# A change to a kernel

A Trainium2 kernel in raw Bass. Each change is traced through the code before it is run; then its result is given, and at the end why.

## The inputs

From the reference program:

~~~python
kernel_name = 'mk_xattn_seq_d1_seqx_r2_432b35'
~~~

The reference program's inputs, by name, type and shape:

~~~text
x: float32 [16, 256, 512]
ctx_1024: float32 [16, 256, 512]
fside_BxSx2_0: float32 [16, 256, 2]
fside_BxS2x2_0: float32 [16, 256, 2]
mask_BxS2_bf1: bool [16, 256]
L0_xattn_q_norm_g: float32 [512]
L0_xattn_q_norm_b: float32 [512]
L0_xattn_kv_norm_g: float32 [512]
L0_xattn_kv_norm_b: float32 [512]
L0_xattn_in_proj_w: float32 [1536, 512]
L0_xattn_in_proj_b: float32 [1536]
L0_xattn_out_proj_w: float32 [512, 512]
L0_xattn_out_proj_b: float32 [512]
L0_xattn_spatial_scale: float32 [16]
L0_xattn_spatial_offset: float32 [16]
L0_xattn_mlp_norm_g: float32 [512]
L0_xattn_mlp_norm_b: float32 [512]
L0_xattn_mlp_w1: float32 [2048, 512]
L0_xattn_mlp_b1: float32 [2048]
L0_xattn_mlp_w2: float32 [512, 2048]
L0_xattn_mlp_b2: float32 [512]
~~~

## The kernel

This version passes the check below. Parts that the changes do not touch are left out, as marked.

~~~python
from contextlib import ExitStack
import concourse.bass as bass
from concourse import mybir
F32 = mybir.dt.float32
F32R = mybir.dt.float32r
BF16 = mybir.dt.bfloat16
F16 = mybir.dt.float16
U8 = mybir.dt.uint8
ALU = mybir.AluOpType
ACT = mybir.ActivationFunctionType
P = 128
LN_EPS = 1e-05
P_SCALE = 2.0 ** 14
HI, LO = 0, 1
PASSES = ((HI, HI), (HI, LO), (LO, HI))
PV_PASSES = ((0, 0), (0, 1), (0, 2), (1, 0), (1, 1))
class Signal:
    def __init__(self, sem, step=1):
        self.sem, self.step, self.count = sem, step, 0
class Queue:
    def __init__(self):
        self.ops, self.seen = [], {}
    def wait(self, *marks):
        for mark in marks:
            if mark is None:
                continue
            signal, value = mark
            if self.seen.get(id(signal), 0) < value:
                self.seen[id(signal)] = value
                self.ops.append(lambda e, s=signal.sem, v=value: e.wait_ge(s, v))
    def do(self, make, signal=None):
        if signal is None:
            self.ops.append(make)
            return None
        signal.count += signal.step
        self.ops.append(lambda e, s=signal: make(e).then_inc(s.sem, s.step))
        return signal, signal.count
# ... lines 38 to 40 left out
def build_block(nc, x, ctx, tok_xy, q_xy, mask, w_qkv, w_o, w_1, w_2, cols, b_o, b_2, sp_scale, sp_offset, out, x1_dram):
    B, L, D = x.shape
    T = ctx.shape[1]
    H = sp_scale.shape[1]
    HD = D // H
    FF = w_1.shape[1]
    KT = D // P
    LC, TC = L // P, T // P
    HG, HPG = H // 4, 4
    MT = FF // P
    N_ITEMS = B * H
    GROUP_TOK = 512
    N_GROUPS = B * L // GROUP_TOK
    GT = GROUP_TOK // P
# ... lines 55 to 57 left out
    with es:
        ARENA = 16512
        top = [ARENA]
        def sb(name, shape, dt, at=None):
            size = mybir.dt.size(dt)
            for s in shape[1:]:
                size *= s
            off = top[0] if at is None else at
            if at is None:
                top[0] += (size + 31) // 32 * 32
                assert top[0] <= 229344, (name, top[0])
            return nc.alloc_sbuf_tensor_at(name, shape, dt, offset=off)
# ... lines 70 to 72 left out
        offset_sb = sb("offset", [P, H], F32)
        q_neg = sb("q_neg", [P, B * LC * 2], F32)
        gq = sb("gq", [P, KT], F32)
        bias_qkv = sb("bias_qkv", [P, 12], F32)
        bias_1 = sb("bias_1", [P, MT], F32)
        neg_half = sb("neg_half", [P, 4], F32)
        stats = sb("stats", [P, 4, 6], F32)
        mean_var = sb("mean_var", [P, 4, 2], F32)
# ... lines 81 to 96 stand in the diff
        x1_t = sb("x1_t", [P, 2, D], F32)
# ... lines 98 to 104 stand in the diff
        PT_RING = 6
        pT = sb("pT", [P, PT_RING, 2, TC * L], F16)
        top[0] = phase1
        w_1_sb = sb("w_1_sb", [P, 2, KT, FF], F32R)
        w_2_sb = sb("w_2_sb", [P, 2, MT, D], F32R)
        hT = sb("hT", [P, 2, 2, KT, GROUP_TOK], F32R)
        hid = sb("hid", [P, 3, 2, GROUP_TOK], F32R)
# ... lines 112 to 119 stand in the diff
        ps_s = [bank("ps_s0"), bank("ps_s1")]
        ps_pt = [bank("ps_pt0"), bank("ps_pt1")]
        ps_pv = bank("ps_pv")
        ps_tr = bank("ps_tr")
        ps_qk = bank("ps_qk")
        ps_vo = bank("ps_vo")
        def sig(name, step=1):
            return Signal(es.enter_context(nc.semaphore(name)), step)
        def dsig(name):
            return sig(name, 16)
        pe, act, dve, pool, sp = Queue(), Queue(), Queue(), Queue(), Queue()
        s_cols, s_small, s_bo = dsig("s_cols"), dsig("s_small"), dsig("s_bo")
        cols_in = sp.do(lambda e: e.dma_start(cols_sb[:], cols), s_cols)
        small_in = None
        for dst, src in ((scale_neg[:], sp_scale.to_broadcast([P, H])), (offset_sb[:], sp_offset.to_broadcast([P, H])),
                         (q_neg[:], q_xy)):
            small_in = sp.do(lambda e, d=dst, s=src: e.dma_start(d, s), s_small)
        G_Q, B_Q, G_KV, B_KV, B_IN, G_M, B_M, B_1 = 0, 4, 8, 12, 16, 28, 32, 36
        s_id, s_cst = sig("s_id"), sig("s_cst")
        pool.wait(pool.do(lambda e: e.memset(ident[:], 0.0), s_id))
# ... lines 140 to 146 stand in the diff
        dve.do(lambda e: e.tensor_scalar(scale_neg[:], scale_neg[:], -1.0, None, ALU.mult), s_cst)
        gq_done = dve.do(lambda e: e.tensor_scalar(gq[:], cols_sb[:, G_Q:G_Q + KT], SCORE_SCALE, None, ALU.mult), s_cst)
        consts_done = dve.do(lambda e: e.tensor_scalar(q_neg[:], q_neg[:], -1.0, None, ALU.mult), s_cst)
        s_w = [dsig("s_w0"), dsig("s_w1")]
        s_w_hi, s_w_lo, s_bmm, s_bcol = sig("s_w_hi"), sig("s_w_lo"), sig("s_bmm"), sig("s_bcol")
        stages = (raw[:], soft[:, 0:4, :, :].rearrange("p a b c -> p a (b c)"))
        w_lo_done = {}
# ... lines 154 to 158 left out
        for sec in range(4):
            stage = stages[sec % 2]
            src = w_o if sec == 3 else w_qkv[:, sec * D:(sec + 1) * D]
            sp.wait(w_lo_done.get(sec - 2), bmm_done if sec >= 2 else None)
            w_in = sp.do(lambda e, d=stage, s=src.rearrange("(k p) n -> p k n", p=P): e.dma_start(d, s), s_w[sec % 2])
            if sec < 3:
                b_ln = B_Q if sec == 0 else B_KV
                pe.wait(w_in, cols_in)
                for m in range(KT):
                    for k in range(KT):
                        mm = lambda e, m=m, k=k, sec=sec, st=stage, b=b_ln: e.matmul(
                            ps_tr[:, sec * KT + m:sec * KT + m + 1], st[:, k, m * P:(m + 1) * P],
                            cols_sb[:, b + k:b + k + 1], start=(k == 0), stop=(k == KT - 1))
                        last = pe.do(mm, s_bmm if (m, k) == (KT - 1, KT - 1) else None)
                bmm_done = last
            act.wait(w_in, gq_done)
            dve.wait(w_in)
            for k in range(KT):
                hi, lo = weight_parts(sec, k)
                g = {0: gq[:, k:k + 1], 3: 1.0}.get(sec, cols_sb[:, G_KV + k:G_KV + k + 1])
                hi_done = act.do(lambda e, o=hi, i=stage[:, k, :], g=g: e.activation(o, i, ACT.Copy, scale=g), s_w_hi)
                dve.wait(hi_done, gq_done)
# ... lines 181 to 187 stand in the diff
        s_raw = [dsig(f"s_raw{i}") for i in range(4)]
        s_st, s_ag, s_ve, s_rs, s_ap = sig("s_st"), sig("s_ag"), sig("s_ve"), sig("s_rs"), sig("s_ap")
# ... lines 190 to 201 stand in the diff
        def got(*key):
            if key not in done and (key[0] in FIRST_USE or any(i < 0 for i in key[1:])):
                return None
# ... lines 205 to 215 stand in the diff
                tok_rows[:], tok_xy[b:b + 1].to_broadcast([P, 2, T])), s_xy)
# ... lines 217 to 234 stand in the diff
            for k in range(KT):
                tr = lambda e, i=i, k=k: e.transpose(ps_tr[:, k * P:(k + 1) * P], raw[:, i, k * P:(k + 1) * P], ident[:])
                last = pe.do(tr, s_xtr if k == KT - 1 else None)
            done["xtr", b, i] = last
        def x_parts(b, i):
            ring, which, tok = b % 2, i // 2, (i % 2) * P
            src = ps_tr[:].rearrange("p (k t) -> p k t", k=KT)
            hi = xT[:, ring, which, HI, :, tok:tok + P]
            lo = xT[:, ring, which, LO, :, tok:tok + P]
            act.wait(got("xtr", b, i), got("qk", 4 * (b - 2) + 3, 1), got("vproj", b - 2, 1))
            hi_done = act.do(lambda e, o=hi, s=src: e.activation(o, s, ACT.Copy), s_xhi)
            dve.wait(hi_done)
            done["xlo", b, i] = done["xlo_last",] = dve.do(lambda e, o=lo, s=src, h=hi: e.tensor_tensor(
                o, s, h.bitcast(F32), ALU.subtract), s_xlo)
        def qk_steps(G, which):
            b, hg = divmod(G, HG)
            ring = b % 2
            steps = []
            for k in range(KT):
                for wp, xp in PASSES:
# ... lines 255 to 292 stand in the diff
            m1 = dve.do(lambda e: e.tensor_scalar(row, src, 0.0, -3.0e38, ALU.is_equal, ALU.mult), s_mrow)
            done["mrow_conv", b] = m1
            dve.wait(m1)
            done["mrow", b] = dve.do(lambda e: e.tensor_scalar(row, row, 3.0e38, None, ALU.mult), s_mrow)
        def v_steps(b, tt):
            ring = b % 2
            steps = []
            for k in range(KT):
                for xp, wp in PASSES:
                    first, last = (k, xp, wp) == (0, 0, 0), (k, xp, wp) == (KT - 1,) + PASSES[-1]
                    mm = lambda e, k=k, wp=wp, xp=xp, f=first, l=last: e.matmul(
                        ps_vo[:], xT[:, ring, 1, xp, k, tt * P:(tt + 1) * P], w_qkv_sb[:, wp, k, 2 * D:3 * D], start=f, stop=l)
                    def step(mm=mm, f=first, l=last):
                        if f:
                            pe.wait(got("xlo", b, 3), got("vo_free"), w_lo_done[2])
                        r = pe.do(mm, s_v if l else None)
                        if l:
                            done["vproj", b, tt] = r
                    steps.append(step)
            return steps
        def v_split(b, tt):
# ... lines 314 to 338 stand in the diff
            act.wait(got("d2max", b))
            done["dist", b] = act.do(lambda e: e.activation(d, d, ACT.Sqrt), s_dist)
        def bias_tile(i):
            b, h = divmod(i, H)
            pool.wait(got("dist", b), got("t", i - SOFT_RING), consts_done, *(stage_free if i < SOFT_RING else ()))
            done["bias", i] = pool.do(lambda e: e.tensor_scalar(
# ... lines 345 to 355 stand in the diff
            dve.wait(got("score", i), got("bias", i), got("exp", i - SOFT_RING))
            for lc in range(LC):
                done["max", i] = done["max", i, lc] = dve.do(lambda e, lc=lc: e.tensor_tensor_reduce(
                    soft[:, i % SOFT_RING, lc, :], ps_s[i % 2][:, lc * T:(lc + 1) * T], soft[:, i % SOFT_RING, lc, :], -1.0, 3.0e38,
                    ALU.add, ALU.min, neg_max[:, i % SOFT_RING, lc:lc + 1]), s_max)
        def exps(i):
            act.wait(got("inv", i - SOFT_RING))
            for lc in range(LC):
                act.wait(got("max", i, lc))
                done["exp", i] = act.do(lambda e, lc=lc: e.activation(
                    soft[:, i % SOFT_RING, lc, :], soft[:, i % SOFT_RING, lc, :], ACT.Exp, scale=-1.0, bias=neg_max[:, i % SOFT_RING, lc:lc + 1],
                    accum_out=row_sum[:, i % SOFT_RING, lc:lc + 1]), s_exp)
        def inverse(i):
            dve.wait(got("exp", i), got("norm", i - SOFT_RING))
            done["inv", i] = dve.do(lambda e: e.reciprocal(row_inv[:, i % SOFT_RING, :], row_sum[:, i % SOFT_RING, :]), s_inv)
        def normalise(i):
            pool.wait(got("inv", i))
            for lc in range(LC):
                done["norm", i] = pool.do(lambda e, lc=lc: e.tensor_scalar(
                    soft[:, i % SOFT_RING, lc, :], soft[:, i % SOFT_RING, lc, :], row_inv[:, i % SOFT_RING, lc:lc + 1], P_SCALE, ALU.mult, ALU.mult), s_norm)
        def p_transpose(i):
            pe.wait(got("norm", i), got("ptlo", i - 2))
            for tc in range(TC):
                for lc in range(LC):
                    tr = lambda e, tc=tc, lc=lc: e.transpose(
                        ps_pt[i % 2][:, tc * L + lc * P:tc * L + (lc + 1) * P], soft[:, i % SOFT_RING, lc, tc * P:(tc + 1) * P], ident[:])
                    r = pe.do(tr, s_t if (tc, lc) == (TC - 1, LC - 1) else None)
            done["t", i] = r
        def p_parts(i):
            hi, lo = pT[:, i % PT_RING, 0, :], pT[:, i % PT_RING, 1, :]
            act.wait(got("t", i), got("pv", (i - PT_RING) // 4) if i >= PT_RING else None)
            hi_done = act.do(lambda e: e.activation(hi, ps_pt[i % 2][:], ACT.Copy), s_pthi)
# ... lines 388 to 406 stand in the diff
            done["y", G] = dve.do(lambda e: e.tensor_scalar(
                attn_y[:], ps_pv[:, 0:L], 1.0 / P_SCALE, bias_qkv[:, 2 * KT + hg:2 * KT + hg + 1], ALU.mult, ALU.add), s_y)
        def attn_parts(G):
            b, hg = divmod(G, HG)
            hi, lo = attnT[:, b % 2, HI, hg, :], attnT[:, b % 2, LO, hg, :]
            act.wait(got("y", G), got("oproj", b - 2, 1))
            hi_done = act.do(lambda e: e.activation(hi, attn_y[:], ACT.Copy), s_ahi)
            pool.wait(hi_done)
            done["alo", G] = pool.do(lambda e: e.tensor_tensor(lo, attn_y[:], hi.bitcast(F32), ALU.subtract), s_alo)
        def o_steps(b, tt):
            steps = []
            for k in range(KT):
                for ap_, wp in PASSES:
                    first, last = (k, ap_, wp) == (0, 0, 0), (k, ap_, wp) == (KT - 1,) + PASSES[-1]
                    mm = lambda e, k=k, wp=wp, ap_=ap_, f=first, l=last: e.matmul(
                        ps_vo[:], attnT[:, b % 2, ap_, k, tt * P:(tt + 1) * P], w_o_sb[:, wp, k, :], start=f, stop=l)
                    def step(mm=mm, f=first, l=last):
                        if f:
                            pe.wait(got("alo", 4 * b + 3), got("vo_free"), w_lo_done[3])
                        r = pe.do(mm, s_o if l else None)
                        if l:
# ... lines 428 to 564 stand in the diff
        s_b2 = dsig("s_b2")
# ... lines 566 to 571 stand in the diff
        ps_acc = [ps_s[0], ps_s[1], ps_pt[0], ps_pt[1]]
        ps_m1 = [ps_pv, ps_qk]
        ps_b1 = ps_vo
# ... lines 575 to 580 stand in the diff
            sp.wait(got("w1lo", m - 4), got("b1m", m - 4), got("w2lo", m - 4))
            done["w1in", m] = sp.do(lambda e: e.dma_start(
                w_stage[:, r, :].rearrange("p (k n) -> p k n", k=KT),
                w_1[:, m * P:(m + 1) * P].rearrange("(k p) n -> p k n", p=P)), s_w1[r])
            done["w2in", m] = sp.do(lambda e: e.dma_start(w_stage[:, 4 + r, :], w_2[m * P:(m + 1) * P, :]), s_w2[r])
        def weight_tile(m):
            r = m % 4
            pe.wait(got("w1in", m), got("b1", m - 1))
            for k in range(KT):
                mm = lambda e, k=k: e.matmul(ps_b1[:, m:m + 1], w_stage[:, r, k * P:(k + 1) * P],
# ... lines 591 to 593 left out
            for k in range(KT):
                hi = w_1_sb[:, HI, k, m * P:(m + 1) * P]
# ... lines 596 to 603 left out
            done["b1", m] = dve.do(lambda e: e.tensor_tensor(bias_1[:, m:m + 1], ps_b1[:, m:m + 1],
                                                             cols_sb[:, B_1 + m:B_1 + m + 1], ALU.add), s_b1)
            pool.wait(w2hi)
            done["w2lo", m] = pool.do(lambda e: e.tensor_tensor(w_2_sb[:, LO, m, :], w_stage[:, 4 + r, :],
                                                                w_2_sb[:, HI, m, :].bitcast(F32), ALU.subtract), s_w2lo)
        def g_load(g):
# ... lines 610 to 617 stand in the diff
        def g_rstd(g):
            dve.wait(got("gag", g))
            ve = dve.do(lambda e: e.tensor_scalar(var_eps[:], mean_var[:, :, 1], LN_EPS, None, ALU.add), s_gve)
            pool.wait(ve)
            done["grs", g] = pool.do(lambda e: e.tensor_tensor(rstd[:], var_eps[:], neg_half[:], ALU.pow), s_grs)
        def g_apply(g, i):
            prev = (g, i - 2) if i >= 2 else (g - 1, i + 2)
            dve.wait(got("grs", g), got("gtr", *prev))
            done["gap", g, i] = dve.do(lambda e: e.tensor_scalar(
                x1_n[:, i % 2, :], x1_g[:, g % 2, i, :], mean_var[:, i, 0:1], rstd[:, i:i + 1], ALU.subtract, ALU.mult), s_gap)
            pool.wait(got("gap", g, i), b2_in)
            done["xb", g, i] = pool.do(lambda e: e.tensor_tensor(x1_g[:, g % 2, i, :], x1_g[:, g % 2, i, :], b_2_sb[:], ALU.add), s_xb)
        def g_transpose(g, i):
            pe.wait(got("gap", g, i), got("glo_last"))
# ... lines 632 to 634 left out
            src = ps_tr[:].rearrange("p (k t) -> p k t", k=KT)
            hi, lo = [hT[:, g % 2, part, :, i * P:(i + 1) * P] for part in (HI, LO)]
            act.wait(got("gtr", g, i), got("m1", (g - 2) * MT + MT - 1),
                     *((got("w2lo", MT - 1), got("w1lo", MT - 1), got("b1m", MT - 1)) if g == 1 else ()))
            hi_done = act.do(lambda e: e.activation(hi, src, ACT.Copy), s_ghi)
            dve.wait(hi_done)
            done["glo", g, i] = done["glo_last",] = dve.do(lambda e: e.tensor_tensor(lo, src, hi.bitcast(F32), ALU.subtract), s_glo)
        def mlp_up(s):
            g, m = divmod(s, MT)
            pe.wait(got("glo", g, GT - 1), got("w1lo", m), got("gelu", s - 2))
# ... lines 645 to 658 left out
        def mlp_down(s):
            g, m = divmod(s, MT)
            pe.wait(got("hlo", s), got("w2lo", m))
            for i in range(GT):
                if m == 0:
                    pe.wait(got("out", g - 1, i))
                for hp, wp in PASSES:
                    mm = lambda e, i=i, hp=hp, wp=wp: e.matmul(
# ... lines 667 to 669 left out
                if m == MT - 1:
                    dve.wait(got("m2", s), got("xb", g, i))
                    done["out", g, i] = dve.do(lambda e, i=i: e.tensor_tensor(
                        x1_g[:, g % 2, i, :], ps_acc[i][:], x1_g[:, g % 2, i, :], ALU.add), s_out)
                    sp.wait(got("out", g, i))
                    done["gst", g, i] = sp.do(lambda e, i=i: e.dma_start(out_rows[g * GT + i], x1_g[:, g % 2, i, :]), s_st2[g % 2 * 4 + i])
        g_load(0)
# ... lines 677 to 682 stand in the diff
            g_apply(0, i)
            g_transpose(0, i)
        for m in range(2):
            weight_tile(m)
            load_weights(m + 4)
        for s in range(N_GROUPS * MT + 1):
            g, m = divmod(s, MT)
# ... lines 690 to 694 left out
                        weight_tile(w)
                    if w + 4 < MT:
                        load_weights(w + 4)
            if s >= 1:
                mlp_down(s - 1)
# ... lines 700 to 705 stand in the diff
                    g_rstd(g + 1)
                if m in (9, 10):
                    g_apply(g + 1, m - 9)
                if 11 <= m < 15:
                    g_transpose(g + 1, m - 11)
                    if m < 13:
                        g_apply(g + 1, m - 9)
        for i in range(GT):
            for g in (N_GROUPS - 2, N_GROUPS - 1):
                sp.wait(got("gst", g, i))
# ... lines 716 to 721 left out
def kernel(**inputs):
# ... lines 723 to 727 left out
    B, L, D = x.shape
# ... lines 729 to 749 left out
    for name, v in lay.items():
        arrays[f"in_{name}"] = np.ascontiguousarray(v)
        aps.append(nc.dram_tensor(f"in_{name}", v.shape, mybir.dt.from_np(v.dtype), kind="ExternalInput").ap())
# ... lines 753 to 756 left out
~~~

## The check

Each version is built for the chip and then run in the instruction-level simulator with its race detector on. The run must end, and the outputs must be finite and agree with the reference within bounds. A version can fail by a data race, a semaphore race, a deadlock, NaN or inf, wrong values, a read of memory that it has not written, or a refusal by the build. The simulator fills memory that was never written with NaN and refuses most reads of bytes that still belong to an earlier tile.

## Change 1, to the kernel above

~~~diff
--- before.py
+++ after.py
@@ -81,16 +81,17 @@
         var_eps = sb("var_eps", [P, 4], F32)
         rstd = sb("rstd", [P, 4], F32)
         phase1 = top[0]
-        b_o_sb = sb("b_o", [P, D], F32)
-        SOFT_RING = 5
+        SOFT_RING = 6
         row_stats = sb("row_stats", [P, 3, SOFT_RING, LC], F32)
         neg_max, row_sum, row_inv = [row_stats[:, i, :, :] for i in range(3)]
         w_qkv_sb = sb("w_qkv_sb", [P, 2, KT, 3 * D], F32R)
         w_o_sb = sb("w_o_sb", [P, 2, KT, D], F32R)
         xT = sb("xT", [P, 2, 2, 2, KT, L], F32R)
-        stack = sb("stack", [P, 4, 2, HPG, L], F32R)
-        qk_parts = sb("qk_parts", [P, 2, 2, L], F32R)
+        STACK_RING = 3
+        stack = sb("stack", [P, STACK_RING, HPG, 2, L], F32R)
+        qk_parts = sb("qk_parts", [P, 3, 2, L], F32R)
         v_parts = sb("v_parts", [P, 2, TC, 3, D], BF16)
+        v_rest = sb("v_rest", [P, D], F32)
         attnT = sb("attnT", [P, 2, 2, HG, L], F32R)
         attn_y = sb("attn_y", [P, L], F32)
         raw = sb("raw", [P, 4, D], F32)
@@ -98,7 +99,6 @@
         dist = sb("dist", [P, 2, LC, T], F32)
         tok_rows = sb("tok_rows", [P, 2, T], F32)
         sq = sb("sq", [P, LC, T], F32)
-        v_rest = sq[:].rearrange("p a b -> p (a b)")
         mask_u8 = sb("mask_u8", [P, T], U8)
         mask_row = sb("mask_row", [P, T], F32)
         soft = sb("soft", [P, SOFT_RING, LC, T], F32)
@@ -112,8 +112,8 @@
         gelu = sb("gelu", [P, 2, GROUP_TOK], F32)
         x1_g = sb("x1_g", [P, 2, GT, D], F32)
         x1_n = sb("x1_n", [P, 2, D], F32)
+        b_o_sb = sb("b_o", [P, D], F32)
         b_2_sb = sb("b_2", [P, D], F32)
-        hT1_at = phase1 + 2 * 2 * 4 * KT * FF // 1 * 0
         w_stage = sb("w_stage", [P, 8, D], F32, at=phase1 + (2 * KT * FF + 2 * MT * D + 2 * KT * GROUP_TOK) * 4)
         def bank(name):
             return es.enter_context(nc.psum_tensor(name, [P, 512], F32))
@@ -140,7 +140,7 @@
         ident_done = pool.do(lambda e: e.affine_select(out=ident[:], in_=ident[:], compare_op=ALU.not_equal, fill=1.0,
                                                        base=0, pattern=[[-1, P]], channel_multiplier=1), s_id)
         pool.wait(ident_done)
-        ones_done = pool.do(lambda e: e.memset(stack[96:97, :, 0, :, :].bitcast(F32), 1.0), s_id)
+        ones_done = pool.do(lambda e: e.memset(stack[96:97, :, :, 0, :].bitcast(F32), 1.0), s_id)
         pool.wait(ones_done)
         half_done = pool.do(lambda e: e.memset(neg_half[:], -0.5), s_id)
         dve.wait(cols_in, small_in)
@@ -181,7 +181,6 @@
                 w_lo_done[sec] = dve.do(lambda e, o=lo, i=stage[:, k, :], g=g, h=hi: e.scalar_tensor_tensor(
                     out=o, in0=i, scalar=g, in1=h.bitcast(F32), op0=ALU.mult, op1=ALU.subtract), s_w_lo)
         stage_free = (w_lo_done[3], w_lo_done[2], bmm_done)
-        bo_in = sp.do(lambda e: e.dma_start(b_o_sb[:], b_o.to_broadcast([P, D])), s_bo)
         dve.wait(bmm_done)
         dve.wait(dve.do(lambda e: e.tensor_tensor(bias_qkv[:], ps_tr[:, 0:12], cols_sb[:, B_IN:B_IN + 12], ALU.add), s_bcol))
         bcol_done = dve.do(lambda e: e.tensor_scalar(bias_qkv[:, 0:KT], bias_qkv[:, 0:KT], SCORE_SCALE, None, ALU.mult), s_bcol)
@@ -190,12 +189,12 @@
         s_xtr, s_xhi, s_xlo = sig("s_xtr"), sig("s_xhi"), sig("s_xlo")
         s_qk, s_qkhi, s_qklo = sig("s_qk"), sig("s_qkhi"), sig("s_qklo")
         s_stack = [dsig(f"s_stack{i}") for i in range(4)]
-        s_v, s_va, s_vr, s_vb, s_vr2, s_vc = [sig(n) for n in ("s_v", "s_va", "s_vr", "s_vb", "s_vr2", "s_vc")]
+        s_v, s_va, s_vr, s_vb, s_vc = [sig(n) for n in ("s_v", "s_va", "s_vr", "s_vb", "s_vc")]
         s_xy, s_sq, s_d2, s_dist = dsig("s_xy"), sig("s_sq"), sig("s_d2"), sig("s_dist")
         s_mu, s_mrow = dsig("s_mu"), sig("s_mrow")
         s_bias, s_score, s_max, s_exp, s_inv, s_norm = [sig(n) for n in ("s_bias", "s_score", "s_max", "s_exp", "s_inv", "s_norm")]
         s_t, s_pthi, s_ptlo, s_pv, s_y, s_ahi, s_alo = [sig(n) for n in ("s_t", "s_pthi", "s_ptlo", "s_pv", "s_y", "s_ahi", "s_alo")]
-        s_o, s_res, s_resb, s_x1 = sig("s_o"), [dsig("s_res0"), dsig("s_res1")], sig("s_resb"), sig("s_x1")
+        s_o, s_res, s_x1 = sig("s_o"), [dsig("s_res0"), dsig("s_res1")], sig("s_x1")
         s_x1st = [dsig("s_x1st0"), dsig("s_x1st1")]
         done = {}
         FIRST_USE = ("xlo_last", "qklo_last", "vo_free", "vc_last", "glo_last")
@@ -205,11 +204,10 @@
             return done[key]
         x_rows = x.rearrange("b (c p) d -> (b c) p d", p=P)
         c_rows = ctx.rearrange("b (c p) d -> (b c) p d", p=P)
-        def load_inputs(b):
-            for i in range(4):
-                src = (x_rows if i < 2 else c_rows)[b * 2 + i % 2]
-                sp.wait(got("xtr", b - 1, i), *(stage_free if b == 0 else ()))
-                done["raw", b, i] = sp.do(lambda e, i=i, s=src: e.dma_start(raw[:, i, :], s), s_raw[i])
+        def load_tile(b, i):
+            src = (x_rows if i < 2 else c_rows)[b * 2 + i % 2]
+            sp.wait(got("xtr", b - 1, i), *(stage_free if b == 0 else ()))
+            done["raw", b, i] = sp.do(lambda e: e.dma_start(raw[:, i, :], src), s_raw[i])
         def load_geometry(b):
             sp.wait(got("sq", b - 1))
             done["xy", b] = sp.do(lambda e, b=b: e.dma_start(
@@ -217,18 +215,19 @@
             sp.wait(got("mrow_conv", b - 1))
             done["mask", b] = sp.do(lambda e, b=b: e.dma_start(mask_u8[96:97, :], mask[b:b + 1, :]), s_mu)
         def norm_stats(b, i):
-            dve.wait(got("raw", b, i), got("ap", b - 1, 3))
-            st = dve.do(lambda e, i=i: e.bn_stats(stats[:, i, :], raw[:, i, :]), s_st)
+            dve.wait(got("raw", b, i), got("ap", b - 1, i), got("rstd", b - 1, i // 2))
+            st = dve.do(lambda e: e.bn_stats(stats[:, i, :], raw[:, i, :]), s_st)
             dve.wait(st)
-            done["ag", b] = dve.do(lambda e, i=i: e.bn_aggr(mean_var[:, i, :], stats[:, i, :]), s_ag)
-        def norm_rstd(b):
-            dve.wait(got("ag", b))
-            ve = dve.do(lambda e: e.tensor_scalar(var_eps[:], mean_var[:, :, 1], LN_EPS, None, ALU.add), s_ve)
-            pool.wait(ve, half_done)
-            done["rstd", b] = pool.do(lambda e: e.tensor_tensor(rstd[:], var_eps[:], neg_half[:], ALU.pow), s_rs)
+            done["ag", b, i] = dve.do(lambda e: e.bn_aggr(mean_var[:, i, :], stats[:, i, :]), s_ag)
+        def norm_rstd(b, which):
+            pair = slice(2 * which, 2 * which + 2)
+            dve.wait(got("ag", b, 2 * which + 1), got("rstd", b - 1, which))
+            ve = dve.do(lambda e: e.tensor_scalar(var_eps[:, pair], mean_var[:, pair, 1], LN_EPS, None, ALU.add), s_ve)
+            pool.wait(ve, half_done, got("ap", b - 1, 2 * which + 1))
+            done["rstd", b, which] = pool.do(lambda e: e.tensor_tensor(rstd[:, pair], var_eps[:, pair], neg_half[:, pair], ALU.pow), s_rs)
         def norm_apply(b, i):
-            dve.wait(got("rstd", b))
-            done["ap", b, i] = dve.do(lambda e, i=i: e.tensor_scalar(
+            dve.wait(got("rstd", b, i // 2))
+            done["ap", b, i] = dve.do(lambda e: e.tensor_scalar(
                 raw[:, i, :], raw[:, i, :], mean_var[:, i, 0:1], rstd[:, i:i + 1], ALU.subtract, ALU.mult), s_ap)
         def x_transpose(b, i):
             pe.wait(got("ap", b, i), got("xlo_last"), ident_done, bcol_done)
@@ -255,38 +254,38 @@
                     first, last = (k, wp, xp) == (0, 0, 0), (k, wp, xp) == (KT - 1,) + PASSES[-1]
                     col = which * D + hg * P
                     mm = lambda e, k=k, wp=wp, xp=xp, f=first, l=last, c=col: e.matmul(
-                        ps_qk[:, 0:L], w_qkv_sb[:, wp, k, c:c + P], xT[:, ring, which, xp, k, :], start=f, stop=l)
+                        ps_qk[:, which * L:(which + 1) * L], w_qkv_sb[:, wp, k, c:c + P], xT[:, ring, which, xp, k, :], start=f, stop=l)
                     def step(mm=mm, f=first, l=last):
                         if f:
-                            pe.wait(got("xlo", b, 2 * which + 1), got("qklo_last"), w_lo_done[which])
+                            pe.wait(got("xlo", b, 2 * which + 1), got("qklo_last"), w_lo_done[1])
                         r = pe.do(mm, s_qk if l else None)
                         if l:
                             done["qk", G, which] = r
                     steps.append(step)
             return steps
-        def qk_split(G, which):
-            b, hg = divmod(G, HG)
-            hi, lo = qk_parts[:, which, HI, :], qk_parts[:, which, LO, :]
-            col = bias_qkv[:, which * KT + hg:which * KT + hg + 1]
-            act.wait(got("qk", G, which), got("stack", G - 1), bcol_done)
-            hi_done = act.do(lambda e, o=hi, c=col: e.activation(o, ps_qk[:, 0:L], ACT.Identity, bias=c), s_qkhi)
-            dve.wait(hi_done)
-            done["qklo", G, which] = done["qklo_last",] = dve.do(lambda e, o=lo, h=hi, c=col: e.scalar_tensor_tensor(
-                out=o, in0=ps_qk[:, 0:L], scalar=c, in1=h.bitcast(F32), op0=ALU.add, op1=ALU.subtract), s_qklo)
+        def qk_split(G):
+            hg = G % HG
+            for which in range(2):
+                src = ps_qk[:, which * L:(which + 1) * L]
+                col = bias_qkv[:, which * KT + hg:which * KT + hg + 1]
+                his, lo_at = (slice(0, 2), 2) if which else (slice(1, 3), 0)
+                hi, lo = qk_parts[:, his, which, :], qk_parts[:, lo_at, which, :]
+                twice = src.rearrange("p (o l) -> p o l", o=1).to_broadcast([P, 2, L])
+                act.wait(got("qk", G, 1), got("stack", G - 1), bcol_done)
+                hi_done = act.do(lambda e, o=hi, i=twice, c=col: e.activation(o, i, ACT.Identity, bias=c), s_qkhi)
+                dve.wait(hi_done)
+                done["qklo", G] = done["qklo_last",] = dve.do(lambda e, o=lo, i=src, h=qk_parts[:, 1, which, :], c=col: e.scalar_tensor_tensor(
+                    out=o, in0=i, scalar=c, in1=h.bitcast(F32), op0=ALU.add, op1=ALU.subtract), s_qklo)
         def stack_copies(G):
-            b, hg = divmod(G, HG)
-            slot = G % 4
-            sp.wait(got("qklo", G, 0), got("qklo", G, 1), got("score", 4 * (G - 4) + 3), got("mrow", b), ones_done)
+            b, ring = G // HG, G % STACK_RING
+            sp.wait(got("qklo", G), got("score", 4 * (G - STACK_RING) + 3), got("mrow", b), ones_done)
             for j in range(HPG):
-                for r, (qp, kp) in enumerate(PASSES_QK):
-                    base = qk_parts[32 * j:32 * j + 32, :, :, :].bitcast(F32).rearrange("p w s l -> p (w s) l")
-                    src = base[:, qp:kp + 3:kp + 2 - qp, :]
-                    dst = stack[32 * r:32 * r + 32, slot, :, j, :].bitcast(F32)
-                    sp.do(lambda e, d=dst, s=src: e.dma_start(d, s), s_stack[slot])
-            dst = stack[96:97, slot, 1, :, :].bitcast(F32)
+                src = qk_parts[32 * j:32 * j + 32, :, :, :].bitcast(F32).rearrange("p r w l -> p r (w l)")
+                dst = stack[0:96, ring, j, :, :].bitcast(F32).rearrange("p w l -> p (w l)")
+                sp.do(lambda e, d=dst, s=src: e.dma_start(d, s), s_stack[ring])
+            dst = stack[96:97, ring, :, 1, :].bitcast(F32)
             src = mask_row[96:97, :].rearrange("p (o t) -> p o t", o=1).to_broadcast([1, HPG, T])
-            done["stack", G] = sp.do(lambda e, d=dst, s=src: e.dma_start(d, s), s_stack[slot])
-        PASSES_QK = ((HI, HI), (HI, LO), (LO, HI))
+            done["stack", G] = sp.do(lambda e: e.dma_start(dst, src), s_stack[ring])
         def mask_steps(b):
             row, src = mask_row[96:97, :], mask_u8[96:97, :]
             dve.wait(got("mask", b), got("stack", 4 * b - 1))
@@ -314,25 +313,28 @@
             a, m, c = [v_parts[:, b % 2, tt, part, :] for part in range(3)]
             act.wait(got("vproj", b, tt), got("pv", 4 * (b - 2) + 3))
             va = act.do(lambda e: e.activation(a, ps_vo[:], ACT.Copy), s_va)
-            dve.wait(va, got("vc_last"), got("d2", b - 1 if b else 0))
-            r1 = done["vo_free",] = dve.do(lambda e: e.tensor_tensor(v_rest, ps_vo[:], a, ALU.subtract), s_vr)
+            dve.wait(va, got("vc_last"))
+            r1 = done["vo_free",] = dve.do(lambda e: e.tensor_tensor(v_rest[:], ps_vo[:], a, ALU.subtract), s_vr)
         def v_split_rest(b, tt):
             _, m, c = [v_parts[:, b % 2, tt, part, :] for part in range(3)]
             r1 = got("vo_free")
             act.wait(r1)
-            vb = act.do(lambda e: e.activation(m, v_rest, ACT.Copy), s_vb)
+            vb = act.do(lambda e: e.activation(m, v_rest[:], ACT.Copy), s_vb)
             pool.wait(r1, vb)
-            done["v", b, tt] = done["vc_last",] = pool.do(lambda e: e.tensor_tensor(c, v_rest, m, ALU.subtract), s_vc)
-        def dist_square(b, c, lc):
-            act.wait(got("xy", b), consts_done, got("d2", b - 1), got("bias", H * (b - 1) - 1), got("v", b, 1) if b else None)
-            dst = (dist[:, b % 2, lc, :], sq[:, lc, :])[c]
-            col = (b * LC + lc) * 2 + c
-            done["sq", b] = act.do(lambda e: e.activation(dst, tok_rows[:, c, :], ACT.Square, bias=q_neg[:, col:col + 1]), s_sq)
+            done["v", b, tt] = done["vc_last",] = pool.do(lambda e: e.tensor_tensor(c, v_rest[:], m, ALU.subtract), s_vc)
+        def dist_square(b, c):
+            act.wait(got("xy", b), consts_done, got("d2", b - 1), got("bias", H * (b - 1) - 1))
+            for lc in range(LC):
+                dst = (dist[:, b % 2, lc, :], sq[:, lc, :])[c]
+                col = (b * LC + lc) * 2 + c
+                done["sq", b] = act.do(lambda e, o=dst, q=col: e.activation(o, tok_rows[:, c, :], ACT.Square, bias=q_neg[:, q:q + 1]), s_sq)
         def dist_sum(b):
+            dve.wait(got("sq", b))
             d = dist[:, b % 2, :, :]
-            dve.wait(got("sq", b))
             done["d2", b] = dve.do(lambda e: e.tensor_tensor(d, d, sq[:], ALU.add), s_d2)
+        def dist_floor(b):
             dve.wait(got("d2", b))
+            d = dist[:, b % 2, :, :]
             done["d2max", b] = dve.do(lambda e: e.tensor_scalar(d, d, 0.0, None, ALU.max), s_d2)
         def dist_sqrt(b):
             d = dist[:, b % 2, :, :]
@@ -345,11 +347,11 @@
                 soft[:, i % SOFT_RING, :, :], dist[:, b % 2, :, :], scale_neg[:, h:h + 1], offset_sb[:, h:h + 1], ALU.mult, ALU.add), s_bias)
         def scores(i):
             b, h = divmod(i, H)
-            slot, j = (i // 4) % 4, i % 4
+            ring, j = (i // 4) % STACK_RING, i % 4
             pe.wait(got("stack", i // 4), got("max", i - 2))
             for lc in range(LC):
-                mm = lambda e, lc=lc: e.matmul(ps_s[i % 2][:, lc * T:(lc + 1) * T], stack[0:97, slot, 0, j, lc * P:(lc + 1) * P],
-                                               stack[0:97, slot, 1, j, :], start=True, stop=True)
+                mm = lambda e, lc=lc: e.matmul(ps_s[i % 2][:, lc * T:(lc + 1) * T], stack[0:97, ring, j, 0, lc * P:(lc + 1) * P],
+                                               stack[0:97, ring, j, 1, :], start=True, stop=True)
                 r = pe.do(mm, s_score if lc == LC - 1 else None)
             done["score", i] = r
         def score_max(i):
@@ -388,19 +390,17 @@
             dve.wait(hi_done)
             done["ptlo", i] = dve.do(lambda e: e.tensor_tensor(lo, ps_pt[i % 2][:], hi, ALU.subtract), s_ptlo)
         ROUNDS = [(tc, pp, vp) for tc in range(TC) for pp, vp in PV_PASSES]
-        def attend(G, first, last):
+        def attend(G):
             b, hg = divmod(G, HG)
             pe.wait(got("ptlo", 4 * G + 3), got("v", b, 1), got("y", G - 1))
-            for n in range(first, last):
-                tc, pp, vp = ROUNDS[n]
+            for n, (tc, pp, vp) in enumerate(ROUNDS):
                 for j in range(HPG):
                     h = hg * HPG + j
                     mm = lambda e, tc=tc, pp=pp, vp=vp, j=j, h=h, n=n: e.matmul(
                         ps_pv[32 * j:32 * j + 32, 0:L], v_parts[:, b % 2, tc, vp, h * HD:(h + 1) * HD],
                         pT[:, (4 * G + j) % PT_RING, pp, tc * L:(tc + 1) * L], start=(n == 0), stop=(n == len(ROUNDS) - 1))
                     r = pe.do(mm, s_pv if (n, j) == (len(ROUNDS) - 1, HPG - 1) else None)
-            if last == len(ROUNDS):
-                done["pv", G] = r
+            done["pv", G] = r
         def attn_scale(G):
             hg = G % HG
             dve.wait(got("pv", G), got("alo", G - 1), bcol_done)
@@ -428,137 +428,83 @@
                             done["oproj", b, tt] = r
                     steps.append(step)
             return steps
-        def load_residual(b, tt):
-            sp.wait(got("x1st", b - 1, tt))
-            r = sp.do(lambda e: e.dma_start(x1_t[:, tt, :], x_rows[b * 2 + tt]), s_res[tt])
-            pool.wait(r, bo_in)
-            done["res", b, tt] = pool.do(lambda e: e.tensor_tensor(x1_t[:, tt, :], x1_t[:, tt, :], b_o_sb[:], ALU.add), s_resb)
+        def load_residual(b):
+            for tt in range(LC):
+                sp.wait(got("x1st", b - 1, tt))
+                done["res", b, tt] = sp.do(lambda e, tt=tt: e.dma_start(x1_t[:, tt, :], x_rows[b * 2 + tt]), s_res[tt])
         def add_residual(b, tt):
             dve.wait(got("oproj", b, tt), got("res", b, tt))
             r = done["vo_free",] = dve.do(lambda e: e.tensor_tensor(x1_t[:, tt, :], ps_vo[:], x1_t[:, tt, :], ALU.add), s_x1)
             sp.wait(r)
             done["x1st", b, tt] = sp.do(lambda e: e.dma_start(x1_dram[b * 2 + tt], x1_t[:, tt, :]), s_x1st[tt])
-        ORDER = (2, 3, 0, 1)
-        load_inputs(0)
-        load_geometry(0)
-        for i in range(4):
-            norm_stats(0, i)
-        norm_rstd(0)
-        for i in ORDER:
-            norm_apply(0, i)
-            x_transpose(0, i)
-            x_parts(0, i)
-        load_inputs(1)
-        mask_steps(0)
-        for G in range(3):
-            for which in range(2):
-                for step in qk_steps(G, which):
-                    step()
-                qk_split(G, which)
-            stack_copies(G)
-        for c in range(2):
-            for lc in range(LC):
-                dist_square(0, c, lc)
-        dist_sum(0)
-        dist_sqrt(0)
-        load_geometry(1)
-        bias_tile(0)
-        for i in range(4):
-            norm_stats(1, i)
-        norm_rstd(1)
-        for tt in range(TC):
-            for step in v_steps(0, tt):
+        fill_vo, fill_qk = [], []
+        ITEM, GROUP, BATCH = 1, HPG, H
+        CTX, X = 1, 0
+        def fill(queue, n):
+            for step in queue[:n]:
                 step()
-            v_split(0, tt)
-            v_split_rest(0, tt)
-        for i in ORDER:
-            norm_apply(1, i)
-            x_transpose(1, i)
-            x_parts(1, i)
-        load_inputs(2)
-        scores(0)
-        fill_vo, fill_qk = [], []
-        LAST_SLOT = N_ITEMS + 19
-        for n in range(LAST_SLOT):
-            b, h = divmod(n, H)
-            G, j = divmod(n, 4)
-            if n + 1 < N_ITEMS:
-                scores(n + 1)
-            if n < N_ITEMS:
-                score_max(n)
-            if 0 <= n - 4 < N_ITEMS:
-                p_parts(n - 4)
-            if j == 2 and G + 3 < B * HG:
-                qk_split(G + 3, 0)
-            if j == 0 and 0 < G and G + 2 < B * HG:
-                qk_split(G + 2, 1)
-                stack_copies(G + 2)
-            if h in (6, 10) and b + 1 < B:
-                v_split(b + 1, h // 4 - 1)
-            if h == 14 and b >= 1:
-                add_residual(b - 1, 0)
-            if h == 2 and b >= 2:
-                add_residual(b - 2, 1)
-            if h in (8, 10, 12) and b + 2 < B:
-                x_parts(b + 2, ORDER[(h - 8) // 2])
-            if h == 0 and 0 < b and b + 1 < B:
-                x_parts(b + 1, ORDER[3])
-            if n % 4 == 2 and n >= 10 and (n - 10) // 4 < B * HG:
-                attn_scale((n - 10) // 4)
-            if 0 <= n - 1 < N_ITEMS:
-                exps(n - 1)
-            if h in (6, 10) and b + 1 < B:
-                v_split_rest(b + 1, h // 4 - 1)
-            if b + 2 < B:
-                if h < 4:
-                    norm_stats(b + 2, ORDER[h])
-                if h == 4:
-                    norm_rstd(b + 2)
-                if h in (5, 6, 8, 10):
-                    norm_apply(b + 2, ORDER[(5, 6, 8, 10).index(h)])
-            if b + 1 < B:
-                if h in (11, 12):
-                    for lc in range(LC):
-                        dist_square(b + 1, h - 11, lc)
-                if h == 6:
-                    mask_steps(b + 1)
-                if h == 13:
-                    dist_sum(b + 1)
-                if h == 14:
-                    dist_sqrt(b + 1)
-                if h == 15 and b + 2 < B:
-                    load_geometry(b + 2)
-            if 0 <= n - 1 < N_ITEMS:
-                inverse(n - 1)
-            if 0 <= n - 2 < N_ITEMS:
-                normalise(n - 2)
-            if n + 1 < N_ITEMS:
-                bias_tile(n + 1)
-            if n % 4 == 2 and n >= 10 and (n - 10) // 4 < B * HG:
-                attn_parts((n - 10) // 4)
-            if h in (3, 7) and b + 1 < B:
-                fill_vo += v_steps(b + 1, h // 4)
-            if h in (11, 15) and 0 < b <= B:
-                fill_vo += o_steps(b - 1, (h - 11) // 4)
-            if j in (0, 2) and G + 3 < B * HG:
-                fill_qk += qk_steps(G + 3, j // 2)
-            for step in fill_vo[:4]:
-                step()
-            fill_vo = fill_vo[4:]
-            if 0 <= n - 3 < N_ITEMS:
-                p_transpose(n - 3)
-            if n % 4 in (0, 1) and n >= 8 and (n - 8) // 4 < B * HG:
-                attend((n - 8) // 4, *((0, 6), (6, len(ROUNDS)))[n % 4])
-            if h in (7, 9, 11, 15) and b + 2 < B:
-                x_transpose(b + 2, ORDER[(7, 9, 11, 15).index(h)])
-            for step in fill_qk[:6]:
-                step()
-            fill_qk = fill_qk[6:]
-            if h == 15 and b + 3 < B:
-                load_inputs(b + 3)
-            if h == 4 and 0 < b <= B:
-                for tt in range(LC):
-                    load_residual(b - 1, tt)
+            del queue[:n]
+        schedule = [
+            (ITEM, -1, scores),
+            (ITEM, 0, score_max),
+            (ITEM, 4, p_parts),
+            (GROUP, -8, qk_split),
+            (GROUP, -8, stack_copies),
+            (GROUP, 10, attn_scale),
+            (BATCH, -11, lambda b: v_split(b, 0)),
+            (BATCH, -7, lambda b: v_split(b, 1)),
+            (BATCH, 29, lambda b: add_residual(b, 0)),
+            (BATCH, 33, lambda b: add_residual(b, 1)),
+        ]
+        for n, i in enumerate((2, 3, 0, 1)):
+            schedule.append((BATCH, 4 * n - 25, lambda b, i=i: x_parts(b, i)))
+        schedule += [
+            (ITEM, 1, exps),
+            (BATCH, -11, lambda b: v_split_rest(b, 0)),
+            (BATCH, -7, lambda b: v_split_rest(b, 1)),
+            (BATCH, -34, lambda b: norm_stats(b, 2)),
+            (BATCH, -30, lambda b: norm_stats(b, 3)),
+            (BATCH, -29, lambda b: norm_rstd(b, CTX)),
+            (BATCH, -27, lambda b: norm_apply(b, 2)),
+            (BATCH, -23, lambda b: norm_apply(b, 3)),
+            (BATCH, -25, lambda b: norm_stats(b, 0)),
+            (BATCH, -22, lambda b: norm_stats(b, 1)),
+            (BATCH, -21, lambda b: norm_rstd(b, X)),
+            (BATCH, -19, lambda b: norm_apply(b, 0)),
+            (BATCH, -15, lambda b: norm_apply(b, 1)),
+            (BATCH, -10, lambda b: dist_square(b, 0)),
+            (BATCH, -10, mask_steps),
+            (BATCH, -6, lambda b: dist_square(b, 1)),
+            (BATCH, -5, dist_sum),
+            (BATCH, -4, dist_floor),
+            (BATCH, -3, dist_sqrt),
+            (ITEM, 1, inverse),
+            (ITEM, 2, normalise),
+            (ITEM, -1, bias_tile),
+            (GROUP, 10, attn_parts),
+            (BATCH, -15, lambda b: fill_vo.extend(v_steps(b, 0))),
+            (BATCH, -11, lambda b: fill_vo.extend(v_steps(b, 1))),
+            (BATCH, 25, lambda b: fill_vo.extend(o_steps(b, 0))),
+            (BATCH, 29, lambda b: fill_vo.extend(o_steps(b, 1))),
+            (GROUP, -11, lambda G: fill_qk.extend(qk_steps(G, 0) + qk_steps(G, 1))),
+            (ITEM, 3, p_transpose),
+            (GROUP, 8, attend),
+        ]
+        for n, i in enumerate((2, 3, 0, 1)):
+            schedule.append((BATCH, 4 * n - 26, lambda b, i=i: x_transpose(b, i)))
+        for n, i in enumerate((2, 3, 0, 1)):
+            schedule.append((BATCH, 4 * n - 41, lambda b, i=i: load_tile(b, i)))
+        schedule += [
+            (BATCH, -17, load_geometry),
+            (BATCH, 20, load_residual),
+        ]
+        for slot in range(min(first for _, first, _ in schedule), N_ITEMS - H + 34):
+            for every, first, step in schedule:
+                k, rest = divmod(slot - first, every)
+                if rest == 0 and 0 <= k < N_ITEMS // every:
+                    step(k)
+            fill(fill_qk, 8)
+            fill(fill_vo, 4)
         phase1_end = (got("oproj", B - 1, 1), got("x1st", B - 1, 0), got("x1st", B - 1, 1), got("vo_free"))
         s_w1 = [dsig(f"s_w1_{i}") for i in range(4)]
         s_w2 = [dsig(f"s_w2_{i}") for i in range(4)]
@@ -566,6 +512,7 @@
         s_w1hi, s_w1lo, s_w2hi, s_w2lo, s_b1m, s_b1 = [sig(n) for n in ("s_w1hi", "s_w1lo", "s_w2hi", "s_w2lo", "s_b1m", "s_b1")]
         s_g = [dsig(f"s_g{i}") for i in range(8)]
         s_gst, s_gag, s_gve, s_grs, s_gap = [sig(n) for n in ("s_gst", "s_gag", "s_gve", "s_grs", "s_gap")]
+        s_gbo = sig("s_gbo")
         s_gtr, s_ghi, s_glo = sig("s_gtr"), sig("s_ghi"), sig("s_glo")
         s_m1, s_gelu, s_hhi, s_hlo, s_m2, s_xb, s_out = [sig(n) for n in ("s_m1", "s_gelu", "s_hhi", "s_hlo", "s_m2", "s_xb", "s_out")]
         s_st2 = [dsig(f"s_st2_{i}") for i in range(8)]
@@ -575,6 +522,7 @@
         out_rows = out.rearrange("b (c p) d -> (b c) p d", p=P)
         for q in (sp, act, dve, pool, pe):
             q.wait(*phase1_end)
+        bo_in = sp.do(lambda e: e.dma_start(b_o_sb[:], b_o.to_broadcast([P, D])), s_bo)
         b2_in = sp.do(lambda e: e.dma_start(b_2_sb[:], b_2.to_broadcast([P, D])), s_b2)
         def load_weights(m):
             r = m % 4
@@ -610,8 +558,11 @@
             for i in range(GT):
                 sp.wait(got("gst", g - 2, i), *[got("x1st", 2 * g + 1, tt) for tt in range(2)])
                 done["gin", g, i] = sp.do(lambda e, i=i: e.dma_start(x1_g[:, g % 2, i, :], x1_dram[g * GT + i]), s_g[g % 2 * 4 + i])
+        def g_bias(g, i):
+            pool.wait(got("gin", g, i), bo_in)
+            done["gbo", g, i] = pool.do(lambda e: e.tensor_tensor(x1_g[:, g % 2, i, :], x1_g[:, g % 2, i, :], b_o_sb[:], ALU.add), s_gbo)
         def g_stats(g, i):
-            dve.wait(got("gin", g, i), got("gap", g - 1, GT - 1))
+            dve.wait(got("gbo", g, i), got("gap", g - 1, GT - 1))
             st = dve.do(lambda e: e.bn_stats(stats[:, i, :], x1_g[:, g % 2, i, :]), s_gst)
             dve.wait(st)
             done["gag", g] = dve.do(lambda e: e.bn_aggr(mean_var[:, i, :], stats[:, i, :]), s_gag)
@@ -677,6 +628,7 @@
         for m in range(4):
             load_weights(m)
         for i in range(GT):
+            g_bias(0, i)
             g_stats(0, i)
         g_rstd(0)
         for i in range(GT):
@@ -700,6 +652,8 @@
             if g + 1 < N_GROUPS:
                 if m == 2:
                     g_load(g + 1)
+                if 3 <= m < 7:
+                    g_bias(g + 1, m - 3)
                 if 4 <= m < 8:
                     g_stats(g + 1, m - 4)
                 if m == 8:
~~~

### Trace

1. The diff in order.
- SBUF layout: `b_o_sb` leaves phase 1 for phase 2, `SOFT_RING` goes 5 to 6, `stack` becomes [P,3,4,2,L], `qk_parts` [P,3,2,L], and `v_rest` gets its own tile instead of aliasing `sq`.
- Ones memset: index order follows the new `stack`.
- `bo_in`: moved after `phase1_end`.
- Semaphores: `s_vr2` and `s_resb` removed, `s_gbo` added.
- Loads and norm: per tile and per pair.
- q/k projection: both halves share bank `ps_qk`, columns 0-255 and 256-511.
- `qk_split(G)`: splits both halves in one call.
- `stack_copies`: four [32,3,512] to [96,512] DMAs plus a mask DMA, ring of 3.
- `v_split`, `dist_*`, `attend`, residual: waits and grouping changed.
- Main loop: replaced by a `schedule` table.
- Phase 2: `g_bias` adds `b_o`.

2. Space. The indices imply D=512, L=T=256, H=16, KT=4. Phase 1 changes: `soft` +2048, `stack` 32768 to 24576 (-8192), `qk_parts` +2048, `v_rest` +2048, `b_o` -2048, `row_stats` 128 to 160 (+32). The net is -4064 bytes.
Phase 2 with FF=2048: 65536+65536+32768+12288+4096+16384+4096+2048+2048 = 204800. Phase 1 bytes after `phase1`: 160+49152+16384+32768+24576+6144+12288+2048+16384+1024+8192+4096+4096+2048+2048+256+1024+12288+12288 = 207264. Phase 2 therefore ends below the phase 1 top, which shrank. Space closes.

3. Do rows of q and k still pair up? For `which=0`, `his=slice(1,3)`, `lo_at=0`: q holds lo, hi, hi. For `which=1`, k holds hi, hi, lo. The products are lo·hi, hi·hi, hi·lo. The DMA takes source order p, r, so row 3p+r gets part r of feature p on both sides, and the contraction does not care about row order. Row 96 has ones at w=0 and the mask at w=1, and `scores` reads `j, 0` and `j, 1`. The source keeps partitions in dim 0 and r inside the partition; the destination's dim 0 is 96 partitions. The Trainium skill asks for partitions from dim 0 only on the SBUF side, and both sides comply. Values agree.

4. Do all `got` keys exist when asked? qk: steps for G enter at slot 4G-11, 24 steps at 8 a slot end at 4G-9, and `qk_split` is at 4G-8. For G=0 that is -11, -9, -8; `x_parts(0,1)` was at -13 and `x_parts(0,3)` at -21. Norm, tile 2: load -41, stats -34, rstd -29, apply -27, transpose -26, parts -25. Tile 1: load -29, stats -22, rstd -21, apply -15, transpose -14, parts -13.
Batch b=1 loads tile 2 at -25, after `xtr 0,2` at -26. `fill_vo` receives 12 steps at slots 1, 5, 9, 13 modulo 16 and drains 4 a slot. `v_split` at -11 and -7 and `add_residual` at 29 and 33 each precede the next group's first step. The last slot is 16(B-1)+33, which reaches `add_residual(B-1,1)`. Every key is written earlier in program order, so the waits form no cycle.

5. Rings. `stack_copies(G)` waits for `score` 4G-9, the last reader of group G-3; that key is written at slot 4G-10. A slot semaphore receives five DMAs, 80 per use, and waits name the full total. For `soft`, `bias_tile(i)` waits for `t` i-6; `exp`, `inv` and `norm` waits protect the three statistics. Stage reuse is closed by `stage_free` for i < 6.

6. Norm state. `norm_rstd` writes `var_eps[:, pair]` after `rstd` of b-1, and Pool writes `rstd[:, pair]` after `ap` of tile 2·which+1, the later of the pair. `norm_stats` waits for both old readers of `mean_var`. DVE queue counts follow issue order. This closes.

7. `v_rest`. DVE waits on `vc_last`, and Pool waited on `vb`, so both readers are finished. `sq` now needs only `got("d2", b - 1)`, which ACT waits for. The removed d2/v waits belonged to the alias.

8. `b_o`. `bo_in` is issued after SP waits on `phase1_end`; `g_bias` waits for `gin` and `bo_in`, and `g_stats` waits for `gbo`. At m=3 `gbo` of tile 0 is recorded and at m=4 its stats ask for it. x1 in DRAM lacks the bias, and it is added once before the norm and the residual. This closes.

9. PSUM in `ps_qk`. Is the second `start` harmful to the first half? The first group is complete by then; the clear touches bits, not data, per the Trainium skill's PSUM page. The next group's start waits `qklo_last`, the final DVE read. PE is ordered against both readers.

10. Do the two readers collide inside `qk_split`? The loop queues on ACT: hi for columns 0-255, then hi for 256-511. ACT's only waits are `act.wait(got("qk", G, 1), got("stack", G - 1), bcol_done)`, identical both times, so the second adds nothing. On DVE: `dve.wait(hi_done)`, then `scalar_tensor_tensor` with `i=src`, columns 0-255 of `ps_qk`.
Once ACT's first hi completes, DVE may read `ps_qk` for lo while ACT starts its second hi on the same bank, all 128 partitions. No line makes ACT wait for `qklo` of `which=0`.

11. Does disjoint column range or read-only access save it? The Trainium skill's PSUM page says the guard is bank × quadrant, not address, and that a ScalarE read against a VectorE read raises `PSUM_COLLISION`, disjoint columns included, with wrong data for the readers. Before the change `qk_split(G,1)` waited on `qk` G,1, whose first matmul waited for `qklo_last` of the first half; sharing the bank removed that chain. For G=0 at slot -8, and each later group, the pair is unordered.

12. Weighing. Space, keys, rings, arithmetic and the bias move close. The unordered ACT and DVE reads of bank `ps_qk` remain, in every group. Whether the detector counts two reads is the uncertainty, as is the builder's treatment of unequal DMA shapes, on which the Trainium skill does not say. The forecast is a PSUM bank conflict at the first `qk_split`.

Verdict before the run: it fails with a data race (chance of passing: 42 in 100).

### Result

The version failed with a data race.

~~~text
PsumBankConflict: PSUM bank conflict (core 0): DVE READ(ps_qk) and the earlier Activation READ(ps_qk) both use PSUM bank 6, partitions 0-31, and nothing orders them: the earlier instruction is Activation instruction #27 and engine DVE is only synchronized with Activation instructions through #26.
Prior Instruction I-1111 : ACT Activation out=[dt.float32r@qk_parts_67_set+256:[[1536, 128], [512, 2], [1, 256]]] in=[dt.float32@ps_qk_set+256:[[512, 128], [0, 2], [1, 256]], dt.float32@bias_qkv_55_set+4:[[12, 128], [1, 1]], 1, 0] func=ActivationFunctionType.Identity  update:S[s_qkhi]++1
Current Instruction I-4792 : DVE TensorScalarPtr wait:S[s_qkhi]>=1 out=[dt.float32r@qk_parts_67_set:[[1536, 128], [1, 256]]] in=[dt.float32@ps_qk_set:[[512, 128], [1, 256]], dt.float32@bias_qkv_55_set:[[12, 128], [1, 1]], dt.float32@qk_parts_67_set+512:[[1536, 128], [1, 256]]] op0=AluOpType.add reverse0=False op1=AluOpType.subtract reverse1=False apply_transpose=False is_tensor_scalar_addr=False is_scalar_tensor_tensor=True is_tensor_tensor_scan=False negate_second_output=False  update:S[s_qklo]++1
~~~

## Trying a fix

Step 10 found it. Activation #27, I-1111, is the second hi read, `ps_qk_set+256`; DVE I-4792 is the first lo read, synchronized only through #26. Both use bank 6. The second hi must wait for the first lo, whose mark `qklo_last` already holds.

~~~diff
--- before.py
+++ after.py
@@ -272,5 +272,5 @@
                 hi, lo = qk_parts[:, his, which, :], qk_parts[:, lo_at, which, :]
                 twice = src.rearrange("p (o l) -> p o l", o=1).to_broadcast([P, 2, L])
-                act.wait(got("qk", G, 1), got("stack", G - 1), bcol_done)
+                act.wait(got("qk", G, 1), got("stack", G - 1), bcol_done, got("qklo_last"))
                 hi_done = act.do(lambda e, o=hi, i=twice, c=col: e.activation(o, i, ACT.Identity, bias=c), s_qkhi)
                 dve.wait(hi_done)
~~~

The four reads of `ps_qk` now run as hi, lo, hi, lo, each behind the one before, and the next group's matmul still waits for the last lo. The new wait names an increment already queued on DVE, so it closes no cycle; at the very first use `got` returns None. No bytes or semaphores are added. The remaining risk is a later fault in the new schedule that this early stop hid; the recounted keys and rings show none. Chance of passing: 86 in 100.

The patched version passed the check.

The run confirms that ordering the second hi read behind the first lo read clears the check; it was not run on a chip. The patch cures the fault. It gives up any overlap of the second activation with the first DVE read in `qk_split`, while the shared bank and the rest of the change stay. Queuing both activations first, with DVE waiting for the second, would be another place to mend.

## Why change 1 failed

The deciding rule comes from the Trainium skill's PSUM page: a ScalarE read against a VectorE read on one bank × quadrant raises `PSUM_COLLISION`, and readers mostly get wrong data. Before the change the second half's matmul waited for `got("qklo_last")`, and ACT waited for `got("qk", G, which)`, which kept ACT behind DVE. Where the reads overlap in time, a chip is harmed too.

The trace in hindsight. The forecast was right. Steps 10 and 11 decided it: the repeated ACT wait adds nothing, and disjoint columns do not separate two engines in one bank. Recounted: the net of -4064 bytes, the 24 steps in three slots, and five DMAs at 80 per use hold. Step 2 takes `FF` as 2048, which the input list gives as the first dimension of `L0_xattn_mlp_w1`. Step 11 is wrong that sharing the bank removed the chain: both halves used `ps_qk[:, 0:L]` before the change, so the bank was shared already. What removed the chain is that both halves are now held at once in separate columns, and the matmuls of both come before the first read of either. The doubt whether the detector counts two reads is settled: it does. The doubt about DMA shapes from [32,3,512] to [96,512] is settled for this check, since the patched version leaves those copies alone and passes.

To carry over. When two halves that used one PSUM bank in turn are held in it side by side, the waits that separated them may be gone. Check by bank × quadrant that every two accesses by different engines are ordered, reads against reads included.
